# A change to a kernel

A Trainium2 kernel in raw Bass. Each change is traced through the code before it is run; then its result is given, and at the end why.

## The inputs

The reference program's inputs, by name, type and shape:

~~~text
x: float32 [6250, 256]
src: int32 [106250]
dst: int32 [106250]
edge_attr_2: float32 [106250, 2]
edge_attr_256: float32 [106250, 256]
L0_gnn_Wq: float32 [256, 256]
L0_gnn_bq: float32 [256]
L0_gnn_Wk: float32 [256, 256]
L0_gnn_bk: float32 [256]
L0_gnn_Wv: float32 [256, 256]
L0_gnn_bv: float32 [256]
L0_gnn_We: float32 [256, 256]
L0_gnn_Ws: float32 [256, 256]
L0_gnn_bs: float32 [256]
L1_gnn_W_forward: float32 [64, 256]
L1_gnn_W_reverse: float32 [64, 256]
L1_gnn_attn_forward: float32 [1, 4, 64]
~~~

## The kernel

This version passes the check below. Parts that the changes do not touch are left out, as marked.

~~~python
from contextlib import ExitStack
import concourse.bass as bass
from concourse import mybir
P = 128
N, E, D = 6250, 106250, 256
NT = (N + P - 1) // P
NPAD = NT * P
LAST_NODES = N - (NT - 1) * P
G = 8
ROWS = G * P
STEP = ROWS - 1
NG = (E - 1 + STEP - 1) // STEP
LAST_ROWS = E - (NG - 1) * STEP
PAD_DST = 8191.0
FAR = -1e38
TABW = 264
MSGW = TABW + 1
ALL_ROUNDS = ROWS // P
XP = (1, 3)
XCOLS = len(XP) * 2 * P
assert NG <= P and LAST_ROWS < ROWS and NG % 4 == 0
NRANK, DIDX, END, DIR0, DIR1 = range(5)
NF = 5
ALU = mybir.AluOpType
ACT = mybir.ActivationFunctionType
AX = mybir.AxisListType
F32 = mybir.dt.float32
I32 = mybir.dt.int32
def at_least(eng, sem, value):
    if isinstance(value, int) and value <= 0:
        return
    eng.wait_ge(sem, value)
def hold(eng, sem, value, passed):
    at_least(eng, sem, value)
    if not isinstance(value, int):
        eng.sem_inc(passed, 1)
def sweep(eng, body, first, last, stop, ways=2):
    for i in range(first):
        body(i, i % ways)
    with eng.Fori(first // ways, last // ways) as turn_:
        for k in range(ways):
            body(turn_ * ways + k, k)
    for i in range(last, stop):
        body(i, i % ways)
def uses(g, buf, per_use, ways=2):
    return (g - buf) * (per_use // ways) + per_use
class Scope:
    def __init__(self, nc, ctx):
        self.nc, self.ctx = nc, ctx
    def sb(self, name, shape, dt=F32):
        return self.ctx.enter_context(self.nc.sbuf_tensor(name, shape, dt))
    def ps(self, name, shape):
        return self.ctx.enter_context(self.nc.psum_tensor(name, shape, F32))
    def sem(self, name):
        return self.ctx.enter_context(self.nc.semaphore(name))
def prepare_edges(nc, keep, nodes, x, weights, src, dst, edge_attr_2, pen_d, off_d, tab0, tab1):
    with ExitStack() as ctx:
        m = Scope(nc, ctx)
        srci, dsti = m.sb("srci", [P, ROWS], I32), m.sb("dsti", [P, ROWS], I32)
        srcf, dstf, dstc = m.sb("srcf", [P, ROWS]), m.sb("dstf", [P, ROWS]), m.sb("dstc", [P, ROWS])
        dirs = m.sb("dirs", [P, ROWS, 2])
        cut = m.sb("cut", [P, ROWS + 1])
# ... lines 63 to 76 left out
        jobs = []
        for half in range(2):
            for k, a in floats.items():
                out = metaf[:, :, k * G + 4 * half:k * G + 4 * half + 4].rearrange("p g t -> p t g")
                jobs.append((a, half, out))
            for k, a in ((0, srcf[:, :]), (1, dstc[:, :])):
                out = ends[:, :, 4 * half:4 * half + 4, k].rearrange("p g t -> p t g")
                jobs.append((a, half, out))
        block = ctx.enter_context(nc.Block())
        @block.sync
# ... lines 87 to 114 left out
        def _(pool):
            pool.memset(ident[:, :], 0.0).then_inc(s_id, 1)
            pool.wait_ge(s_id, 1)
            pool.affine_select(out=ident[:, :], in_=ident[:, :], compare_op=ALU.not_equal, fill=1.0,
                               base=0, pattern=[[-1, P]], channel_multiplier=1).then_inc(s_id, 1)
            pool.iota(keep["iotai"][:, :], pattern=[[1, ROWS]], base=0, channel_multiplier=0).then_inc(s_id, 1)
            pool.iota(pcoli[:, :], pattern=[[0, 1]], base=0, channel_multiplier=1).then_inc(s_id, 1)
# ... lines 122 to 153 left out
            v.tensor_scalar(nrank[:, :], rank[:, :], -1.0, None, ALU.mult).then_inc(s_cols, 1)
            for n, (_, _, out) in enumerate(jobs):
                v.wait_ge(s_tr, n + 1)
                v.tensor_copy(out, pt[n % 2][:, 0:4 * NG].rearrange("p (t g) -> p t g", t=4)).then_inc(s_ev, 1)
            v.wait_ge(s_tr, len(jobs) + 1)
            v.tensor_reduce(topf[:, 0:1], pt[0][0:1, 0:NG], AX.X, ALU.max).then_inc(s_top, 1)
            v.wait_ge(s_top, 1)
            v.tensor_copy(topi[:, :], topf[:, 0:1]).then_inc(s_top, 1)
            v.tensor_copy(keep["low"][:, :], pt[0][0:1, P:P + NG]).then_inc(s_top, 1)
        @block.tensor
        def _(pe):
            pe.wait_ge(s_id, 2)
            pe.wait_ge(s_cols, 2)
            for n, (a, half, _) in enumerate(jobs):
                at_least(pe, s_ev, n - 1)
                for t in range(4):
                    lo = (4 * half + t) * P
                    last = pe.transpose(pt[n % 2][:, t * NG:(t + 1) * NG], a[0:NG, lo:lo + P], ident[0:NG, 0:NG])
                last.then_inc(s_tr, 1)
            pe.wait_ge(s_ev, len(jobs))
            pe.wait_ge(s_off, 3)
            pe.transpose(pt[0][0:1, P:P + NG], low[0:NG, :], ident[0:NG, 0:NG])
            pe.transpose(pt[0][0:1, 0:NG], span[0:NG, :], ident[0:NG, 0:NG]).then_inc(s_tr, 1)
WAYS = 4
def live_tile(i):
    return not isinstance(i, int) or 0 <= i < NT
def norm_sums(v, i, b, x, st, mv, q):
    v.bn_stats(st[b][:, :], x).then_inc(q["stats"], 1)
    hold(v, q["stats"], i + 1, q["passed"])
    v.bn_aggr(mv[b][:, :], st[b][:, :]).then_inc(q["mv"], 1)
def norm_factors(v, i, b, mv, nrm, q):
    v.wait_ge(q["root"], i + 1)
    v.reciprocal(nrm[b][:, 0:1], nrm[b][:, 2:3]).then_inc(q["recip"], 1)
    v.wait_ge(q["recip"], i + 1)
    v.scalar_tensor_tensor(out=nrm[b][:, 1:2], in0=mv[b][:, 0:1], scalar=-1.0, in1=nrm[b][:, 0:1],
                           op0=ALU.mult, op1=ALU.mult).then_inc(q["nrm"], 1)
def norm_root(a, i, b, mv, nrm, eps, q):
    a.wait_ge(q["mv"], i + 1)
    a.activation(nrm[b][:, 2:3], mv[b][:, 1:2], ACT.Sqrt, bias=eps[:, 0:1]).then_inc(q["root"], 1)
def norm_relu(a, i, b, x, h, nrm, q):
    hold(a, q["nrm"], i + 1, q["relu"])
    hold(a, q["turned"], i + 1 - WAYS, q["relu"])
    a.activation(h[b][:, :], x, ACT.Relu, bias=nrm[b][:, 1:2], scale=nrm[b][:, 0:1]).then_inc(q["h"], 1)
def turn(pe, i, b, h, hps, ident, q):
    pe.wait_ge(q["h"], i + 1)
    at_least(pe, q["hT"], i - 1)
    for k in range(2):
        last = pe.transpose(hps[b % 2][:, k * P:(k + 1) * P], h[b][:, k * P:(k + 1) * P], ident[:, :])
    last.then_inc(q["turned"], 1)
def copy_turned(a, i, b, hps, hT, q):
    a.wait_ge(q["turned"], i + 1)
    at_least(a, q["proj"], i + 1 - WAYS)
    a.activation(hT[b][:, :], hps[b % 2][:, 0:D], ACT.Copy).then_inc(q["hT"], 1)
def project_nodes(nc, keep, nodes, q_d, kv_d, skip_d):
    with ExitStack() as ctx:
        m = Scope(nc, ctx)
        X, W, bias = nodes["x"], nodes["W"], nodes["bias"]
        ways = range(WAYS)
        h = [m.sb(f"h{b}", [P, D]) for b in ways]
        hT = [m.sb(f"hT{b}", [P, D]) for b in ways]
        res = [m.sb(f"res{b}", [P, 4 * D]) for b in ways]
        st = [m.sb(f"st{b}", [P, 6]) for b in ways]
        mv = [m.sb(f"mv{b}", [P, 2]) for b in ways]
        nrm = [m.sb(f"nrm{b}", [P, 3]) for b in ways]
        eps = m.sb("eps", [P, 1])
        hps = [m.ps(f"hps{b}", [P, 512]) for b in range(2)]
        proj = [m.ps(f"proj{b}", [P, 4 * D]) for b in range(2)]
        q = {n: m.sem(f"n0_{n}") for n in ("passed", "relu", "stats", "mv", "root", "recip", "nrm", "h", "turned", "hT",
                                           "proj", "sum", "res", "scaled", "eps")}
        s_out = [m.sem(f"n0_out{b}") for b in ways]
        ident = keep["ident"]
        block = ctx.enter_context(nc.Block())
        @block.sync
        def _(sp):
            def store(i, b):
                sp.wait_ge(q["res"], i + 1)
                rows = bass.ds(i * P, P)
                sp.dma_start(q_d[rows, :], res[b][:, 0:D]).then_inc(s_out[b], 16)
                sp.dma_start(kv_d[rows, :], res[b][:, D:3 * D]).then_inc(s_out[b], 16)
                sp.dma_start(skip_d[rows, :], res[b][:, 3 * D:]).then_inc(s_out[b], 16)
            sweep(sp, store, WAYS, NT - 1, NT, WAYS)
            for b in ways:
                sp.wait_ge(s_out[b], 48 * ((NT + WAYS - 1 - b) // WAYS))
            sp.wait_ge(nodes["cleared"], 16 * (3 + len(XP)))
        @block.vector
        def _(v):
            v.memset(eps[:, :], 1e-5).then_inc(q["eps"], 1)
            def finish(i, b):
                v.wait_ge(q["proj"], i + 1)
                if not (isinstance(i, int) and i < WAYS):
                    v.wait_ge(s_out[b], uses(i, b, 48, WAYS) - 48)
                for k in range(2):
                    last = v.tensor_tensor(res[b][:, k * 512:(k + 1) * 512], proj[b % 2][:, k * 512:(k + 1) * 512],
                                           bias[:, k * 512:(k + 1) * 512], ALU.add)
                last.then_inc(q["sum"], 1)
                v.wait_ge(q["sum"], i + 1)
                v.tensor_tensor(res[b][:, 3 * D:], res[b][:, 3 * D:], X[:, i, :], ALU.add).then_inc(q["res"], 1)
            def step(i, b):
                if live_tile(i):
                    norm_sums(v, i, b, X[:, i, :], st, mv, q)
                if live_tile(i - 1):
                    norm_factors(v, i - 1, (b - 1) % WAYS, mv, nrm, q)
                if isinstance(i, int) and i == 1:
                    v.wait_ge(nodes["w"], 128)
                    v.tensor_scalar(W[:, :, 0:D], W[:, :, 0:D], 32.0 ** -0.5, None, ALU.mult)
                    v.tensor_scalar(bias[:, 0:D], bias[:, 0:D], 32.0 ** -0.5, None, ALU.mult).then_inc(q["scaled"], 1)
                    v.wait_ge(q["scaled"], 1)
                if live_tile(i - 3):
                    finish(i - 3, (b - 3) % WAYS)
            v.wait_ge(nodes["loaded"], 32)
            sweep(v, step, 2 * WAYS, NT - 1, NT + 3, WAYS)
        @block.scalar
        def _(a):
            a.wait_ge(q["eps"], 1)
            def step(i, b):
                if live_tile(i):
                    norm_root(a, i, b, mv, nrm, eps, q)
                if live_tile(i - 1):
                    norm_relu(a, i - 1, (b - 1) % WAYS, X[:, i - 1, :], h, nrm, q)
                if live_tile(i - 2):
                    copy_turned(a, i - 2, (b - 2) % WAYS, hps, hT, q)
            sweep(a, step, 2 * WAYS, NT - 1, NT + 2, WAYS)
        @block.tensor
        def _(pe):
            def project(i, b):
                pe.wait_ge(q["hT"], i + 1)
                at_least(pe, q["sum"], i - 1)
                for n in range(2):
                    for k in range(2):
                        last = pe.matmul(proj[b % 2][:, n * 512:(n + 1) * 512], hT[b][:, k * P:(k + 1) * P],
                                         W[:, k, n * 512:(n + 1) * 512], start=(k == 0), stop=(k == 1))
                last.then_inc(q["proj"], 1)
            def step(i, b):
                if live_tile(i):
                    turn(pe, i, b, h, hps, ident, q)
                if isinstance(i, int) and i == 1:
                    pe.wait_ge(q["scaled"], 1)
                if live_tile(i - 1):
                    project(i - 1, (b - 1) % WAYS)
            sweep(pe, step, 2 * WAYS, NT - 1, NT + 1, WAYS)
def edge_layer(nc, keep, layer, pen_d, tab, off_d=None, kv_d=None, q_d=None, edge_attr=None, We_d=None, fr_d=None):
    first = layer == 0
    H = 8 if first else 4
    C = D // 8 if first else 64
    PARTS = 4 if first else 2
    TP = G // PARTS
    FRW = 2 * (C + H)
    DEN = D
    with ExitStack() as ctx:
        m = Scope(nc, ctx)
        L = f"L{layer}_"
        two = range(2)
        if first:
            KV = [m.sb(f"{L}KV{b}", [P, G, 2 * D]) for b in two]
            Q = [m.sb(f"{L}Q{b}", [P, G, D]) for b in two]
            ea = [m.sb(f"{L}ea{b}", [P, G, D]) for b in two]
            eaT = [m.sb(f"{L}eaT{b}", [P, 4 * P]) for b in two]
            We = m.sb(f"{L}We", [P, 2, D])
            VAL = [m.sb(f"{L}VE{b}", [P, G, D]) for b in two]
            spread = [m.sb(f"{L}spread{b}", [P, XCOLS]) for b in two]
            Qn = [m.sb(f"{L}Qn{b}", [P, D]) for b in two]
            T = m.ps(f"{L}T", [P, 512])
            Qx = m.ps(f"{L}Qx", [P, 512])
            Ep = [m.ps(f"{L}E{b}", [P, 512]) for b in two]
        else:
            FR = [m.sb(f"{L}FR{b}", [P, G, FRW]) for b in two]
            VAL = [m.sb(f"{L}M{b}", [P, G, C + H]) for b in two]
        idx = [m.sb(f"{L}idx{b}", [P, G, 2], I32) for b in range(4)]
        alpha = [m.sb(f"{L}alpha{b}", [P, G, H]) for b in two]
        pen = [m.sb(f"{L}pen{b}", [H, ROWS + 1]) for b in two]
        fwd = m.sb(f"{L}fwd", [H, ROWS])
        top = [m.sb(f"{L}top{b}", [H, ROWS]) for b in two]
        dif = [m.sb(f"{L}dif{b}", [P, (G + 1) * H]) for b in two]
        far = m.sb(f"{L}far", [H, 1])
        wgt = [m.sb(f"{L}wgt{b}", [P, (G + 1) * H]) for b in two]
        msg = [m.sb(f"{L}msg{b}", [P, G, MSGW]) for b in two]
        mask = [m.sb(f"{L}mask{b}", [P, G, P]) for b in two]
        O = [m.sb(f"{L}O{b}", [P, TABW]) for b in two]
        node = [m.sb(f"{L}node{b}", [P, 1], I32) for b in two]
        opened = [m.sb(f"{L}open{b}", [1, DEN + H]) for b in two]
        carry = [m.sb(f"{L}carry{b}", [1, DEN + H]) for b in two]
        turned = m.ps(f"{L}aT", [P, ROWS])
        back = m.ps(f"{L}back", [P, 512])
        Op = m.ps(f"{L}Op", [P, 512])
        names = ["passed", "ve", "prod", "alpha", "fwd", "top", "dif", "aT", "back", "before", "wgt", "row0", "den",
                 "msg", "dist", "mask", "carry", "sum", "rows", "idx", "setup"]
        names += ["we", "kj", "t", "tT", "e", "apart", "spread", "qx"] if first else []
        s = {n: m.sem(L + n) for n in names}
        s_in = [[m.sem(f"{L}in{b}_{p}") for p in range(PARTS)] for b in two]
        s_ea = [m.sem(f"{L}ea_in{b}") for b in two] if first else None
        s_q = [m.sem(f"{L}q_in{b}") for b in two] if first else None
        s_pen = [m.sem(f"{L}pen_in{b}") for b in two]
        s_put = [m.sem(f"{L}put{b}") for b in two]
        def gathers_q(p, rounds):
            return first and (rounds > 1 or p not in XP)
        ident, metaf, ends, iota = keep["ident"], keep["metaf"], keep["ends"], keep["iota"]
        need_rounds = keep["top"]
        block = ctx.enter_context(nc.Block())
        def choose(eng, program):
            most = eng.value_load(need_rounds[0:1, 0:1])
            with eng.If(most < P):
                program(1)
            with eng.Else():
                program(ALL_ROUNDS)
        def live(i):
            return not isinstance(i, int) or 0 <= i < NG
        @block.sync
        def _(sp):
            if first:
                sp.dma_start(We[:, :, :], We_d.rearrange("(k p) n -> p k n", p=P)).then_inc(s["we"], 16)
            def spread_in(i, b):
                low = sp.value_load(keep["low"][0:1, bass.ds(i, 1)], min_val=0, max_val=NPAD - P)
                at_least(sp, s["qx"], len(XP) * (i - 1))
                sp.dma_start(spread[b][:, :], off_d[bass.ds(i, 1), :].to_broadcast([P, XCOLS])).then_inc(s_q[b], 16)
                sp.dma_start(Qn[b][:, :], q_d[bass.ds(low, P), :]).then_inc(s_q[b], 16)
            def step(i, b, rounds):
                if first and rounds == 1:
                    spread_in(i, b)
                if first:
                    at_least(sp, s["t"], 4 * (i - 1))
                    if isinstance(i, int) and i == NG - 1:
                        full = LAST_ROWS // P
                        lo = i * STEP
                        sp.dma_start(ea[b][:, 0:full, :], edge_attr[lo:lo + full * P, :].rearrange("(t p) d -> p t d", p=P)
                                     ).then_inc(s_ea[b], 16)
                        sp.dma_start(ea[b][0:LAST_ROWS % P, full, :], edge_attr[lo + full * P:E, :]).then_inc(s_ea[b], 16)
                    else:
                        sp.dma_start(ea[b][:, :, :], edge_attr[bass.ds(i * STEP, ROWS), :].rearrange(
                            "(t p) d -> p t d", p=P)).then_inc(s_ea[b], 16)
                at_least(sp, s["top"], i - 1)
                sp.dma_start(pen[b][:, :], pen_d[bass.ds(i, 1), :].to_broadcast([H, ROWS + 1])).then_inc(s_pen[b], 16)
            choose(sp, lambda rounds: sweep(sp, lambda i, b: step(i, b, rounds), 4, NG - 2, NG))
        @block.gpsimd
        def _(pool):
            def program(rounds):
                lag = 4 if rounds == 1 else 2
                def gather(i, k, p):
                    b, t0 = k % 2, p * TP
                    if p == 0:
                        hold(pool, s["idx"], i + 1, s["passed"])
                    hold(pool, s["alpha"], PARTS * (i - 2) + p + 1, s["passed"])
                    for t in range(t0, t0 + TP):
                        if first:
                            pool.indirect_dma_start(out=KV[b][:, t, :], out_offset=None, in_=kv_d,
                                                    in_offset=bass.IndirectOffsetOnAxis(ap=idx[k][:, t, 0:1], axis=0)
                                                    ).then_inc(s_in[b][p], 16)
                        if gathers_q(p, rounds):
                            pool.indirect_dma_start(out=Q[b][:, t, :], out_offset=None, in_=q_d,
                                                    in_offset=bass.IndirectOffsetOnAxis(ap=idx[k][:, t, 1:2], axis=0)
                                                    ).then_inc(s_in[b][p], 16)
                        if not first:
                            pool.indirect_dma_start(out=FR[b][:, t, :], out_offset=None, in_=fr_d,
                                                    in_offset=bass.IndirectOffsetOnAxis(ap=idx[k][:, t, 0:1], axis=0)
                                                    ).then_inc(s_in[b][p], 16)
                def put(g, b):
                    for r in range(rounds):
                        c = b if rounds == 1 else r % 2
                        hold(pool, s["rows"], rounds * g + r + 1, s["passed"])
                        pool.indirect_dma_start(out=tab, out_offset=bass.IndirectOffsetOnAxis(ap=node[c][:, 0:1], axis=0),
                                                in_=O[c][:, :], in_offset=None, bounds_check=N - 1, oob_is_err=False
                                                ).then_inc(s_put[c], 16)
                def step(i, k):
                    for p in range(PARTS):
                        if live(i):
                            gather(i, k, p)
                        if p == PARTS // 2 - 1 and live(i - lag):
                            put(i - lag, k % 2)
                sweep(pool, step, 4, NG - 4, NG + lag, 4)
                for c in range(2):
                    pool.wait_ge(s_put[c], 16 * rounds * NG // 2)
            choose(pool, program)
        @block.tensor
        def _(pe):
            if first:
                pe.wait_ge(s["we"], 16)
            def program(rounds):
                def attr_turn(i, b, p):
                    n = 4 * i + p
                    if p == 0:
                        pe.wait_ge(s_ea[b], uses(i, b, 16) + (16 if isinstance(i, int) and i == NG - 1 else 0))
                    at_least(pe, s["tT"], n)
                    for u in range(2):
                        for k in range(2):
                            last = pe.transpose(T[:, (2 * u + k) * P:(2 * u + k + 1) * P],
                                                ea[b][:, 2 * p + u, k * P:(k + 1) * P], ident[:, :])
                    last.then_inc(s["t"], 1)
                def attr_project(i, b, p):
                    n = 4 * i + p
                    pe.wait_ge(s["tT"], n + 1)
                    at_least(pe, s["ve"], n - 1)
                    for u in range(2):
                        for k in range(2):
                            last = pe.matmul(Ep[p % 2][:, u * D:(u + 1) * D], eaT[p % 2][:, (2 * u + k) * P:(2 * u + k + 1) * P],
                                             We[:, k, :], start=(k == 0), stop=(k == 1))
                    last.then_inc(s["e"], 1)
                def attrs(i, b, p):
                    if not first or not live(i):
                        return
                    attr_project(i, b, p)
                    if p < 3:
                        attr_turn(i, b, p + 1)
                    elif live(i + 1):
                        attr_turn(i + 1, 1 - b, 0)
                def spread_q(i, b, p):
                    if not first or rounds > 1 or not live(i):
                        return
                    at_least(pe, s["spread"], i + 1)
                    k = XP.index(p)
                    at_least(pe, s["prod"], 4 * i + XP[k - 1] + 1 if k else 4 * (i - 1) + XP[-1] + 1)
                    for u in range(2):
                        lo = (2 * k + u) * P
                        last = pe.matmul(Qx[:, u * D:(u + 1) * D], spread[b][:, lo:lo + P], Qn[b][:, :], start=True, stop=True)
                    last.then_inc(s["qx"], 1)
                def scores_turn(g, b):
                    pe.wait_ge(s["alpha"], PARTS * (g + 1))
                    at_least(pe, s["fwd"], g)
                    for t in range(G):
                        last = pe.transpose(turned[0:H, t * P:(t + 1) * P], alpha[b][:, t, :], ident[:, :])
                    last.then_inc(s["aT"], 1)
                def scores_back(g, b):
                    hold(pe, s["dif"], g, s["passed"])
                    hold(pe, s["top"], g + 1, s["passed"])
                    for t in range(G):
                        pe.transpose(back[:, t * H:(t + 1) * H], top[b][:, t * P:(t + 1) * P], ident[0:H, 0:H])
                    before = far[:, :] if isinstance(g, int) and g == 0 else top[1 - b][:, STEP:ROWS]
                    pe.transpose(back[0:1, G * H:(G + 1) * H], before, ident[0:H, 0:H]).then_inc(s["back"], 1)
                def run_sums(g, b, half):
                    if rounds > 1:
                        tiles = range(G if half == 0 else 0)
                    else:
                        tiles = range(half * G // 2, (half + 1) * G // 2)
                    for r in range(rounds if tiles else 0):
                        c = b if rounds == 1 else r % 2
                        if 0 in tiles:
                            if r == 0:
                                pe.wait_ge(s["msg"], g + 1)
                                pe.wait_ge(s["den"], g + 1)
                            pe.wait_ge(s["mask"], rounds * g + r + 1)
                            at_least(pe, s["rows"], rounds * g + r)
                        for t in tiles:
                            last = pe.matmul(Op[:, 0:MSGW], mask[c][:, t, :], msg[b][:, t, :], start=(t == 0),
                                             stop=(t == G - 1))
                            if t == G // 2 and not (isinstance(g, int) and g == 0):
                                pe.wait_ge(s["carry"], g)
                                pe.matmul(Op[:, 0:DEN + H], mask[c][0:1, 0, :], carry[b][:, :], start=False, stop=False)
                        if G - 1 in tiles:
                            last.then_inc(s["sum"], 1)
                def step(i, b):
                    attrs(i, b, 0)
                    if live(i - 1):
                        scores_turn(i - 1, 1 - b)
                    attrs(i, b, 1)
                    spread_q(i, b, XP[0])
                    if live(i - 2):
                        run_sums(i - 2, b, 0)
                    attrs(i, b, 2)
                    spread_q(i, b, XP[1])
                    if live(i - 1):
                        scores_back(i - 1, 1 - b)
                    attrs(i, b, 3)
                    if live(i - 2):
                        run_sums(i - 2, b, 1)
                if first:
                    attr_turn(0, 0, 0)
                sweep(pe, step, 4, NG - 2, NG + 2)
            choose(pe, program)
        @block.scalar
        def _(a):
            def program(rounds):
                def attr_copy(i, b, p):
                    n = 4 * i + p
                    a.wait_ge(s["t"], n + 1)
                    at_least(a, s["e"], n - 1)
                    a.activation(eaT[p % 2][:, :], T[:, :], ACT.Copy).then_inc(s["tT"], 1)
                def indices(i, k):
                    if live(i):
                        a.activation(idx[k][:, :, :], ends[:, i, :, :], ACT.Copy).then_inc(s["idx"], 1)
                def weights(g, b):
                    a.wait_ge(s["dif"], g + 1)
                    at_least(a, s["msg"], g - 1)
                    at_least(a, s["carry"], g - 2)
                    a.activation(wgt[b][:, 0:G * H], dif[b][:, 0:G * H], ACT.Exp)
                    a.activation(wgt[b][0:1, G * H:], dif[b][0:1, G * H:], ACT.Exp).then_inc(s["wgt"], 1)
                def side_columns(g, b):
                    at_least(a, s["sum"], rounds * (g - 1))
                    a.activation(msg[b][:, :, TABW:MSGW], metaf[:, g, DIDX * G:(DIDX + 1) * G].unsqueeze(2), ACT.Copy)
                    a.wait_ge(s["wgt"], g + 1)
                    at_least(a, s["row0"], g)
                    a.activation(msg[b][:, :, DEN:DEN + H], wgt[b][:, 0:G * H].rearrange("p (t h) -> p t h", h=H),
                                 ACT.Copy).then_inc(s["den"], 1)
                def rows(g, b, r):
                    c = b if rounds == 1 else r % 2
                    a.wait_ge(s["sum"], rounds * g + r + 1)
                    if rounds == 1:
                        if not (isinstance(g, int) and g < 2):
                            a.wait_ge(s_put[c], uses(g, b, 16) - 16)
                    else:
                        at_least(a, s_put[c], 16 * (4 * g + r // 2))
                    if r == 0:
                        at_least(a, s["carry"], g - 1)
                        a.activation(opened[b][:, :], Op[0:1, 0:DEN + H], ACT.Copy)
                    a.activation(node[c][:, :], Op[:, TABW:MSGW], ACT.Copy, bias=PAD_DST)
                    a.activation(O[c][:, :], Op[:, 0:TABW], ACT.Copy).then_inc(s["rows"], 1)
                def spread_masks(i, b):
                    if rounds > 1 or not live(i):
                        return
                    a.wait_ge(s_q[b], uses(i, b, 32))
                    a.activation(spread[b][:, :], spread[b][:, :], ACT.Abs, bias=keep["pcol"][:, 0:1]).then_inc(s["apart"], 1)
                    a.wait_ge(s["apart"], i + 1)
                    a.activation(spread[b][:, :], spread[b][:, :], ACT.Relu, bias=1.0, scale=-1.0).then_inc(s["spread"], 1)
                def masks(g, b, half=None):
                    for r in range(rounds):
                        c = b if rounds == 1 else r % 2
                        n = rounds * g + r
                        if half != 1:
                            hold(a, s["sum"], n - 1, s["passed"])
                        for t in range(G // 2 if half == 1 else 0, G // 2 if half == 0 else G):
                            last = a.activation(mask[c][:, t, :], iota[:, r * P:(r + 1) * P], ACT.Abs,
                                                bias=metaf[:, g, NRANK * G + t:NRANK * G + t + 1])
                        if half == 0:
                            return
                        last.then_inc(s["dist"], 1)
                        a.wait_ge(s["dist"], n + 1)
                        a.activation(mask[c][:, :, :], mask[c][:, :, :], ACT.Relu, bias=1.0, scale=-1.0
                                     ).then_inc(s["mask"], 1)
                        if rounds > 1:
                            rows(g, b, r)
                def step0(i, k):
                    b = k % 2
                    if live(i):
                        attr_copy(i, b, 1)
                    if live(i - 2) and rounds == 1:
                        masks(i - 2, b, 1)
                    if live(i - 2):
                        side_columns(i - 2, b)
                    if live(i):
                        attr_copy(i, b, 2)
                    if live(i - 2) and rounds > 1:
                        masks(i - 2, b)
                    if live(i):
                        attr_copy(i, b, 3)
                    if live(i - 1):
                        weights(i - 1, 1 - b)
                    indices(i + 2, (k + 2) % 4)
                    if live(i + 1):
                        attr_copy(i + 1, 1 - b, 0)
                    spread_masks(i + 1, 1 - b)
                    if live(i - 2) and rounds == 1:
                        rows(i - 2, b, 0)
                    if live(i - 1) and rounds == 1:
                        masks(i - 1, 1 - b, 0)
                def step1(i, k):
                    b = k % 2
                    if live(i - 2):
                        side_columns(i - 2, b)
                    if live(i - 1):
                        weights(i - 1, 1 - b)
                    indices(i + 2, (k + 2) % 4)
                    if live(i - 1) and rounds == 1:
                        masks(i - 1, 1 - b)
                    if live(i - 2):
                        if rounds > 1:
                            masks(i - 2, b)
                        else:
                            rows(i - 2, b, 0)
                indices(0, 0)
                indices(1, 1)
                if first:
                    attr_copy(0, 0, 0)
                    spread_masks(0, 0)
                sweep(a, step0 if first else step1, 4, NG - 4, NG + 2, 4)
            if first:
                assert DEN + H == TABW
            choose(a, program)
        @block.vector
        def _(v):
            v.memset(far[:, :], FAR).then_inc(s["setup"], 1)
            v.wait_ge(s["setup"], 1)
            def program(rounds):
                def form0(i, b, p):
                    n, ts = 4 * i + p, slice(2 * p, 2 * p + 2)
                    e = Ep[p % 2][:, :].rearrange("p (t d) -> p t d", t=2)
                    v.wait_ge(s["e"], n + 1)
                    v.wait_ge(s_in[b][p], uses(i, b, 16 * TP * (2 if gathers_q(p, rounds) else 1)))
                    v.tensor_tensor(KV[b][:, ts, 0:D], KV[b][:, ts, 0:D], e, ALU.add).then_inc(s["kj"], 1)
                    at_least(v, s["msg"], i - 1)
                    v.tensor_tensor(VAL[b][:, ts, :], KV[b][:, ts, D:], e, ALU.add).then_inc(s["ve"], 1)
                    v.wait_ge(s["kj"], n + 1)
                    if gathers_q(p, rounds):
                        qs = Q[b][:, ts, :]
                    else:
                        qs = Qx[:, :].rearrange("p (t d) -> p t d", t=2)
                        v.wait_ge(s["qx"], len(XP) * i + XP.index(p) + 1)
                    v.tensor_tensor(Q[b][:, ts, :], qs, KV[b][:, ts, 0:D], ALU.mult).then_inc(s["prod"], 1)
                    v.wait_ge(s["prod"], n + 1)
                    at_least(v, s["aT"], i - 1)
                    at_least(v, s["dif"], i - 1)
                    v.tensor_reduce(alpha[b][:, ts, :], Q[b][:, ts, :].rearrange("p t (h c) -> p t h c", c=C),
                                    AX.X, ALU.add).then_inc(s["alpha"], 1)
                def form1(i, b, p):
                    n, ts, w = 2 * i + p, slice(p * TP, p * TP + TP), C + H
                    v.wait_ge(s_in[b][p], uses(i, b, 16 * TP))
                    for k, d in enumerate((DIR0, DIR1)):
                        part = FR[b][:, ts, k * w:(k + 1) * w]
                        amount = metaf[:, i, d * G + p * TP:d * G + p * TP + TP].unsqueeze(2).to_broadcast([P, TP, w])
                        last = v.tensor_tensor(part, part, amount, ALU.mult)
                    last.then_inc(s["prod"], 1)
                    v.wait_ge(s["prod"], n + 1)
                    at_least(v, s["msg"], i - 1)
                    v.tensor_tensor(VAL[b][:, ts, :], FR[b][:, ts, 0:w], FR[b][:, ts, w:], ALU.add).then_inc(s["ve"], 1)
                    v.wait_ge(s["ve"], n + 1)
                    at_least(v, s["aT"], i - 1)
                    at_least(v, s["dif"], i - 1)
                    sc = VAL[b][:, ts, C:]
                    v.scalar_tensor_tensor(out=alpha[b][:, ts, :], in0=sc, scalar=0.2, in1=sc, op0=ALU.mult,
                                           op1=ALU.max).then_inc(s["alpha"], 1)
                def scans(g, b):
                    before = far[:, 0:1] if isinstance(g, int) and g == 0 else top[1 - b][:, STEP:ROWS]
                    v.wait_ge(s_pen[b], uses(g, b, 16))
                    v.wait_ge(s["aT"], g + 1)
                    at_least(v, s["top"], g)
                    v.tensor_tensor_scan(fwd[:, :], pen[b][:, 0:ROWS], turned[0:H, :], before, ALU.add, ALU.max
                                         ).then_inc(s["fwd"], 1)
                    v.wait_ge(s["fwd"], g + 1)
                    at_least(v, s["back"], g)
                    v.tensor_tensor_scan(top[b][:, ::-1], pen[b][:, ROWS:0:-1], fwd[:, ::-1], FAR, ALU.add, ALU.max
                                         ).then_inc(s["top"], 1)
                def differences(g, b):
                    v.wait_ge(s["back"], g + 1)
                    at_least(v, s["wgt"], g - 1)
                    v.tensor_copy(dif[b][0:1, G * H:], back[0:1, G * H:(G + 1) * H]).then_inc(s["before"], 1)
                    v.tensor_tensor(dif[b][:, 0:G * H], alpha[b][:, :, :].rearrange("p t h -> p (t h)"),
                                    back[:, 0:G * H], ALU.subtract)
                    if not first:
                        at_least(v, s["sum"], rounds * (g - 1))
                        v.tensor_tensor(msg[b][:, :, DEN + H:DEN + 2 * H], back[:, 0:G * H].rearrange(
# ... lines 690 to 694 left out
                def carried(g, b):
                    if isinstance(g, int) and g == 0:
                        return
                    v.wait_ge(s["rows"], rounds * (g - 1) + 1)
                    v.wait_ge(s["wgt"], g + 1)
                    at_least(v, s["sum"], rounds * (g - 1))
                    f = wgt[b][0:1, G * H:(G + 1) * H]
                    v.tensor_tensor(carry[b][:, 0:DEN].rearrange("p (h c) -> p h c", c=C),
                                    opened[1 - b][:, 0:DEN].rearrange("p (h c) -> p h c", c=C),
                                    f.unsqueeze(2).to_broadcast([1, H, C]), ALU.mult)
                    v.tensor_tensor(carry[b][:, DEN:], opened[1 - b][:, DEN:], f, ALU.mult).then_inc(s["carry"], 1)
                def messages(g, b):
# ... lines 707 to 712 left out
                    v.wait_ge(s["ve"], PARTS * (g + 1))
                    if first:
                        val = VAL[b][:, :, :].rearrange("p t (h c) -> p t h c", c=C)
                    else:
                        val = VAL[b][:, :, 0:C].unsqueeze(2).to_broadcast([P, G, H, C])
                    v.tensor_tensor(msg[b][:, :, 0:DEN].rearrange("p t (h c) -> p t h c", c=C), val, w4, ALU.mult
                                    ).then_inc(s["msg"], 1)
                form = form0 if first else form1
                def step(i, b):
                    order = [0, 1, "scans", None, 2, "dif", 3] if first else ["scans", None, 0, "dif", 1]
                    for what in order:
                        if what is None:
# ... lines 725 to 738 left out
def between(nc, keep, x1, skip_d, tab0, Wf, Wr, attn, fr_d):
    H, C = 8, 32
    F, H1 = 64, 4
    FW = F + H1
    with ExitStack() as ctx:
# ... lines 744 to 748 left out
        W = m.sb("Wfr", [P, 2, 2 * FW])
        inv = m.sb("b_inv", [P, NT, H])
        A = m.sb("b_A", [P, NT, TABW])
# ... lines 752 to 769 left out
        def _(sp):
            for half, ts in enumerate(halves):
                rows = slice(ts.start * P, ts.stop * P)
                sp.dma_start(A[:, ts, :], tab0[rows, :].rearrange("(t p) d -> p t d", p=P)).then_inc(s_in[half], 16)
                sp.dma_start(x1[:, ts, :], skip_d[rows, :].rearrange("(t p) d -> p t d", p=P)).then_inc(s_in[half], 16)
                if half == 0:
                    for n, w in enumerate((Wf, Wr)):
                        sp.dma_start(wrows[:, n, :], w).then_inc(q["w"], 16)
                    sp.dma_start(arow[:, :], attn.rearrange("a h f -> (a h) f")).then_inc(q["w"], 16)
            def store(i, b):
                hold(sp, q["fr"], i + 1, q["passed"])
                sp.dma_start(fr_d[bass.ds(i * P, P), :], fr[b][:, :]).then_inc(s_fr[b], 16)
# ... lines 782 to 785 left out
        def _(pool):
            def scale(i):
                acc = A[:, i, 0:D].rearrange("p (h c) -> p h c", c=C)
                pool.tensor_tensor(acc, acc, inv[:, i, :].unsqueeze(2).to_broadcast([P, H, C]), ALU.mult
                                   ).then_inc(q["scaled"], 1)
            for half, ts in enumerate(halves):
                pool.wait_ge(q["inv"], 2 * half + 2)
                with pool.Fori(ts.start, ts.stop) as i:
                    scale(i)
        @block.vector
        def _(v):
# ... lines 797 to 800 left out
            v.tensor_copy(W[:, :, :].rearrange("p k n -> p (k n)"), wps[:, 0:4 * FW]).then_inc(q["preped"], 1)
            for half, ts in enumerate(halves):
                v.wait_ge(s_in[half], 32)
                v.tensor_scalar(inv[:, ts, :], A[:, ts, D:D + H], 1e-16, None, ALU.add).then_inc(q["inv"], 1)
                v.wait_ge(q["inv"], 2 * half + 1)
                v.reciprocal(inv[:, ts, :], inv[:, ts, :]).then_inc(q["inv"], 1)
            def step(i, b):
                if live_tile(i):
                    v.wait_ge(q["scaled"], i + 1)
                    v.tensor_tensor(x1[:, i, :], x1[:, i, :], A[:, i, 0:D], ALU.add).then_inc(q["x1"], 1)
                    hold(v, q["x1"], i + 1, q["passed"])
                    norm_sums(v, i, b, x1[:, i, :], st, mv, q)
                if live_tile(i - 1):
                    norm_factors(v, i - 1, (b - 1) % WAYS, mv, nrm, q)
# ... lines 815 to 818 left out
            def copy_rows(i, b):
                a.wait_ge(q["proj"], i + 1)
                if not (isinstance(i, int) and i < WAYS):
                    a.wait_ge(s_fr[b], uses(i, b, 16, WAYS) - 16)
                a.activation(fr[b][:, :], proj[b % 2][:, 0:2 * FW], ACT.Copy).then_inc(q["fr"], 1)
            def step(i, b):
                if live_tile(i):
                    norm_root(a, i, b, mv, nrm, eps, q)
                if live_tile(i - 1):
                    norm_relu(a, i - 1, (b - 1) % WAYS, x1[:, i - 1, :], h, nrm, q)
                if live_tile(i - 2):
                    copy_turned(a, i - 2, (b - 2) % WAYS, hps, hT, q)
                if live_tile(i - 3):
                    copy_rows(i - 3, (b - 3) % WAYS)
            sweep(a, step, 2 * WAYS, NT - 1, NT + 3, WAYS)
        @block.tensor
        def _(pe):
# ... lines 836 to 838 left out
            for k in range(2):
                for n in range(2):
                    at = (2 * k + n) * FW
                    half = wrows[:, n, k * P:(k + 1) * P]
                    pe.transpose(wps[:, at:at + F], half, ident[0:F, 0:F])
                    last = pe.matmul(wps[:, at + F:at + FW], half, acol[:, :], start=True, stop=True)
            last.then_inc(q["prep"], 1)
            pe.wait_ge(q["preped"], 2)
            def project(i, b):
                pe.wait_ge(q["hT"], i + 1)
                at_least(pe, q["fr"], i - 1)
                for k in range(2):
                    last = pe.matmul(proj[b % 2][:, 0:2 * FW], hT[b][:, k * P:(k + 1) * P], W[:, k, :],
                                     start=(k == 0), stop=(k == 1))
                last.then_inc(q["proj"], 1)
            def step(i, b):
                if live_tile(i):
                    turn(pe, i, b, h, hps, ident, q)
                if live_tile(i - 1):
                    project(i - 1, (b - 1) % WAYS)
            sweep(pe, step, 2 * WAYS, NT - 1, NT + 1, WAYS)
def finish(nc, keep, x1, tab1, out):
    H, C = 4, 64
    PER = 7
    chunks = [slice(t, min(t + PER, NT)) for t in range(0, NT, PER)]
    with ExitStack() as ctx:
        m = Scope(nc, ctx)
        A = m.sb("f_A", [P, NT, TABW])
# ... lines 867 to 877 left out
        block = ctx.enter_context(nc.Block())
        def add(eng, c, done):
            eng.wait_ge(q["prod"], c + 1)
            eng.tensor_tensor(A[:, chunks[c], 0:D], A[:, chunks[c], 0:D], x1[:, chunks[c], :], ALU.add
                              ).then_inc(done, 1)
        @block.sync
        def _(sp):
# ... lines 885 to 888 left out
            for c, ts in enumerate(chunks):
                sp.wait_ge(q["odd"] if c % 2 else q["even"], c // 2 + 1)
                full = min(ts.stop, NT - 1)
                sp.dma_start(out[ts.start * P:full * P, :].rearrange("(t p) d -> p t d", p=P),
# ... lines 893 to 899 left out
        def _(pool):
            for c in range(1, len(chunks), 2):
                add(pool, c, q["odd"])
        @block.tensor
        def _(pe):
            pe.wait_ge(q["col"], 1)
            pe.transpose(ps[0:H, 0:P], mcol[:, :], ident[:, :]).then_inc(q["colT"], 1)
            pe.wait_ge(q["diag"], 1)
            pe.matmul(ps[:, P:P + H], ones[:, :], diag[:, :], start=True, stop=True).then_inc(q["g"], 1)
        @block.scalar
        def _(a):
            a.wait_ge(q["sub"], 1)
            a.activation(w[:, :, :], w[:, :, :], ACT.Exp).then_inc(q["exp"], 1)
        @block.vector
        def _(v):
            DEN, MAX = A[:, :, D:D + H], A[:, :, D + H:TABW]
# ... lines 916 to 942 left out
def build(nc, x, src, dst, edge_attr_2, edge_attr_256, Wq, bq, Wk, bk, Wv, bv, We, Ws, bs, Wf, Wr, attn, out):
    def scratch(name, shape):
        return nc.dram_tensor(name, shape, F32, kind="Internal").ap()
# ... lines 946 to 948 left out
    pen_d, off_d = scratch("pen_d", [NG, ROWS + 1]), scratch("off_d", [NG, XCOLS])
    with ExitStack() as ctx:
        m = Scope(nc, ctx)
        keep = {
# ... lines 953 to 960 left out
        }
        with ExitStack() as inner:
            n = Scope(nc, inner)
            nodes = {"x": n.sb("x_all", [P, NT, D]), "W": n.sb("Wqkvs", [P, 2, 4 * D]), "bias": n.sb("bias4", [P, 4 * D]),
# ... lines 965 to 975 left out
_INS = ["x", "src", "dst", "edge_attr_2", "edge_attr_256", "L0_gnn_Wq", "L0_gnn_bq", "L0_gnn_Wk", "L0_gnn_bk",
        "L0_gnn_Wv", "L0_gnn_bv", "L0_gnn_We", "L0_gnn_Ws", "L0_gnn_bs", "L1_gnn_W_forward", "L1_gnn_W_reverse",
        "L1_gnn_attn_forward"]
def kernel(**inputs):
# ... lines 980 to 985 left out
    for name in _INS:
        a = _np.ascontiguousarray(inputs[name])
        arrays[f"in_{name}_dram"] = a
        args.append(nc.dram_tensor(f"in_{name}_dram", a.shape, _mybir.dt.from_np(a.dtype), kind="ExternalInput").ap())
    args.append(nc.dram_tensor("out_0_dram", [N, D], F32, kind="ExternalOutput").ap())
# ... lines 991 to 994 left out
~~~

## The check

Each version is built for the chip and then run in the instruction-level simulator with its race detector on. The run must end, and the outputs must be finite and agree with the reference within bounds. A version can fail by a data race, a semaphore race, a deadlock, NaN or inf, wrong values, a read of memory that it has not written, or a refusal by the build. The simulator fills memory that was never written with NaN and refuses most reads of bytes that still belong to an earlier tile. The race detector takes semaphore waits and drains, with what follows from them, as order. Queue order serves between TensorE's matmuls and transposes, except in the row-tile case below; on another engine it does not order a compute instruction's write after an earlier compute instruction's read, whatever the distance. It also counts as data races, when nothing orders them, two engines on one PSUM bank and 32-partition quadrant, reads included; two matmuls from different row tiles of one tiling mode into one bank and quadrant; and two Pool instructions in which different Q7 cores both read or both write the same 16 partitions, the cores being counted from each operand's start partition. A wait on an engine's compute instruction covers its earlier compute instructions. Most reads of SBUF or PSUM bytes last written under another tensor's name are refused, padding included.

## Change 1, to the kernel above

~~~diff
--- before.py
+++ after.py
@@ -351,7 +351,7 @@
         block = ctx.enter_context(nc.Block())
         def choose(eng, program):
             most = eng.value_load(need_rounds[0:1, 0:1])
-            with eng.If(most < P):
+            with eng.If(most < 1):
                 program(1)
             with eng.Else():
                 program(ALL_ROUNDS)
~~~

### Trace

1. The diff has one hunk, in `choose` inside `edge_layer`: `eng.If(most < P)` becomes `eng.If(most < 1)`. It touches no buffer, bank or count directly. It selects `program(1)` or `program(ALL_ROUNDS)`, with `ALL_ROUNDS = 8`, for every engine of both layers.

2. Which branch runs? `most` is `keep["top"]`, made from `tensor_reduce(topf[:, 0:1], pt[0][0:1, 0:NG], ..., ALU.max)` over the transposed `span`. The exact `span` lines are left out. NG = ceil(106249/1023) = 104 groups hold about 1024 edges each, with 6250 nodes and 17 edges per node on average. A largest span of 0 would mean a single destination in every group. So `most < 1` is false, and all five engines read the same value and take `program(8)`.

3. Layer 0, round counts. `masks(g,b)` waits `sum` ≥ 8g+r-1, writes `mask[r%2]`, then calls `rows(g,b,r)`, which waits `sum` ≥ 8g+r+1. PE waits `mask` ≥ 8g+r+1 and `rows` ≥ 8g+r. For g=0, r=0 these are mask 1 and rows 0. For g=50, r=3 they are mask 404 and rows 403. Slots and the `Op` bank are handed over once per round.

4. Puts. `rows` waits `s_put[c]` ≥ 16·(4g + r//2). Four puts per group fall on each c, so earlier ones have landed. The final wait is 16·8·104//2 = 6656 = 16·4·104, which matches.

5. Layer 0, Q. `gathers_q` is now true for p=1,3. The wait is `uses(i,b,64)`, and TP·2 = 4 DMAs of 16 give 64. The indices for padded rows of the last group (881 live rows) come from `dstc`, whose computation is left out. `Qx`, `spread` and `Qn` stay unused, and SP skips `spread_in` while PE returns early from `spread_q`.

6. Layer 0, does the engine order close a cycle? PE at step i runs `attrs(i,b,1)`, then `run_sums(i-2, b, 0)`, which for rounds > 1 takes `tiles = range(G if half == 0 else 0)`, i.e. all eight tiles and all eight rounds. `scores_back(i-1)` comes only after it. ACT in `step0` calls `side_columns(i-2)`, `attr_copy(i,b,2)`, `masks(i-2, b)`, and only then `weights(i-1)`. `attr_copy(i,b,2)` needs `t` ≥ 4i+3, issued by PE in `attrs(i,b,1)`. Pool issues `put(i-2)` after gathers p=0,1 with lag 2, and those gathers wait only on `alpha` of group i-2. The masks therefore precede the wait that depends on `scores_back`, and the printed layer 0 order moves.

7. Layer 0, carry. `carried(g)` waits `rows` ≥ 8(g-1)+1, after `opened` was copied at r == 0. Its overwrite of `carry[b]` waits `sum` ≥ 8(g-1), covering every round of g-2. That agrees with PE reading `carry[b]` in each round.

8. Layer 1 uses `step1`. For rounds = 8 its ACT order is `side_columns(i-2, b)`, `weights(i-1, 1-b)`, `indices`, and last `masks(i-2, b)`. Does `weights` depend on what PE does after `run_sums`? At i=2, `weights(1, 1)` opens with `a.wait_ge(s["dif"], g + 1)`, so `dif` ≥ 2. The second `dif` belongs to `differences(1)`, whose first line is `v.wait_ge(s["back"], g + 1)`, so `back` ≥ 2. The increment itself is among left-out lines, but `scores_back`'s `hold(pe, s["dif"], g, ...)` fits one per group.

9. PE trips in layer 1. Step 0: nothing live. Step 1: `scores_turn(0)`, `scores_back(0)`, so `back` = 1. Step 2: `scores_turn(1)`, then `run_sums(0, 0, 0)`, which reaches `pe.wait_ge(s["mask"], rounds * g + r + 1)`, so `mask` ≥ 1. `scores_back(1)`, the source of `back` = 2, is behind it on the same queue.

10. Who raises `mask` to 1? Only `masks`. In `step1` with rounds = 8, the call guarded by `live(i - 1) and rounds == 1` is skipped, and `masks(i-2)` is first live at i=2, after `weights(1)`. So ACT waits for `dif` 2, Vector for `back` 2, PE for `mask` 1, and PE's waited-for increment sits behind ACT's wait. The cycle closes on every schedule. With rounds = 1, `masks(0)` was issued at step 1, so this cycle did not exist.

11. Could another wait free it? `top` and `aT` for group 1 can be reached by Vector and PE, but neither feeds `mask`. Pool's `put(0)` waits `rows` ≥ 1, which also follows `mask`. Nothing breaks the cycle.

12. Weighing: races and padding indices in the eight-round path are at most possible and rest partly on unseen lines. The layer 1 wait cycle at step 2 is certain once the Else branch is taken. Layer 0 is expected to finish and the run then to stop in layer 1 with PE, ACT and Vector waiting on each other.

Verdict before the run: it deadlocks (chance of passing: 4 in 100).

### Result

The version deadlocked.

~~~text
DeadlockException: Deadlock detected!
simulate(): machine quiescent with 55 timeline(s) still parked — deadlock:
  core 0 I-10678: parked on SemWait { wait: SyncWait { sync_type: semaphore, id: 220, ant_name: Some("L1_rows"), wait_mode: sem_ge_imm, wait_value: Some(1), wait_reg: None }, receive_overhead_ns: 8 }
  core 0 I-11817: parked on SemWait { wait: SyncWait { sync_type: semaphore, id: 217, ant_name: Some("L1_mask"), wait_mode: sem_ge_imm, wait_value: Some(1), wait_reg: None }, receive_overhead_ns: 29 }
  core 0 I-13393: parked on SemWait { wait: SyncWait { sync_type: semaphore, id: 208, ant_name: Some("L1_dif"), wait_mode: sem_ge_imm, wait_value: Some(2), wait_reg: None }, receive_overhead_ns: 8 }
[cut]
~~~

## Trying a fix

Steps 8 to 10 already found this fault. The message shows its links: I-11817 parked on L1_mask at 1, the first round of run_sums(0), and I-13393 on L1_dif at 2, weights(1). I-10678 on L1_rows at 1 follows; the rest is cut.

~~~diff
--- before.py
+++ after.py
@@ -607,4 +607,6 @@
                     if live(i - 2):
                         side_columns(i - 2, b)
+                        if rounds > 1:
+                            masks(i - 2, b)
                     if live(i - 1):
                         weights(i - 1, 1 - b)
@@ -612,9 +614,6 @@
                     if live(i - 1) and rounds == 1:
                         masks(i - 1, 1 - b)
-                    if live(i - 2):
-                        if rounds > 1:
-                            masks(i - 2, b)
-                        else:
-                            rows(i - 2, b, 0)
+                    if live(i - 2) and rounds == 1:
+                        rows(i - 2, b, 0)
                 indices(0, 0)
                 indices(1, 1)
~~~

With eight rounds, step1 now issues masks(i-2) before weights(i-1), so PE can finish run_sums and reach scores_back. Each wgt those masks' sums need came from the previous step, and indices stay behind weights. The one-round order is unchanged. Counts and buffers are unchanged too. The remaining risk is a cycle through the left-out Vector order, or a race in layer 1's eight-round path that the deadlock hid. Chance of passing: 85 in 100.

The patched version passed the check.

The run confirms that, with eight rounds, `masks(i - 2, b)` ahead of `weights(i - 1, 1 - b)` in `step1` lets the program end and pass; the patched version was not run on a chip. The patch cures the cycle and keeps the changed test. PE's order of `run_sums` and `scores_back` is another possible place to mend.

## Why change 1 failed

The deciding rule comes from the code: an engine cannot pass its own unmet wait to reach the increment that would free it. Before the change the same lines were protected, because `most < P` selected `program(1)`, where `masks(i - 1, 1 - b)` runs a step earlier. A chip would hang too, since the Trainium skill's page on debugging hangs names unsatisfiable semaphore waits as a cause.

The trace in hindsight. Step 10 decided it, joining the ACT order of step 8 to the PE order of step 9. One statement is false: step 6 says "those gathers wait only on `alpha` of group i-2", but at p == 0 `gather` also has `hold(pool, s["idx"], i + 1, s["passed"])`. ACT raises that count at its step i-2, so no cycle follows. Step 2's branch choice rested on left-out `span` lines, and step 8 on the left-out `dif` increment. The `L1_` names in the message settle that layer 0 was got through. The patched version passed with only the ACT order of `step1` changed, which bears out steps 8 to 10.

To carry over. When a change sends execution into a branch that did not run before, trace each engine's queue order there for every layer separately. Check that no increment sits behind a wait that depends on it, as with `run_sums` and `scores_back` here.
